# A change to a kernel

A Trainium2 kernel in raw Bass. Each change is traced through the code before it is run; then its result is given, and at the end why.

## The inputs

From the reference program:

~~~python
kernel_name = 'mk_lm_tower_d2_tok_ids768_r4_8aaa90'
~~~

The reference program's inputs, by name, type and shape:

~~~text
x: int32 [8, 512]
L0_tok_wte: float32 [50257, 192]
L0_tok_W_proj: float32 [512, 192]
L0_tok_ln_w: float32 [192]
L0_tok_ln_b: float32 [192]
L0_tok_W_val: float32 [512, 192]
L0_tok_W_out: float32 [192, 512]
L0_tok_trace0: float32 [8, 64, 64]
L0_attn_W_qkv: float32 [192, 576]
L0_attn_W_proj: float32 [192, 192]
L0_attn_b_proj: float32 [192]
L0_attn_proj_mat: float32 [44, 16]
L0_ffn_phi: float32 [192, 64, 1]
L0_ffn_scale: float32 [1]
L0_ffn_w1: float32 [64, 192, 768]
L0_ffn_b1: float32 [64, 768]
L0_ffn_w2: float32 [64, 768, 192]
L0_ffn_b2: float32 [64, 192]
L1_attn_w_qkv: float32 [192, 576]
L1_attn_b_qkv: float32 [576]
L1_attn_w_proj: float32 [192, 192]
L1_attn_b_proj: float32 [192]
L1_ffn_ln1_g: float32 [192]
L1_ffn_ln1_b: float32 [192]
L1_ffn_qkv_w: float32 [192, 576]
L1_ffn_qkv_b: float32 [576]
L1_ffn_proj_w: float32 [192, 192]
L1_ffn_proj_b: float32 [192]
L1_ffn_ln2_g: float32 [192]
L1_ffn_ln2_b: float32 [192]
L1_ffn_gate_w: float32 [192, 8]
L1_ffn_w1: float32 [8, 192, 768]
L1_ffn_b1: float32 [8, 768]
L1_ffn_w2: float32 [8, 768, 192]
L1_ffn_b2: float32 [8, 192]
~~~

## The kernel

This version passes the check below. Parts that the changes do not touch are left out, as marked.

~~~python
import concourse.bass as bass
from concourse import mybir
F32 = mybir.dt.float32
BF16 = mybir.dt.bfloat16
I32 = mybir.dt.int32
U32 = mybir.dt.uint32
ALU = mybir.AluOpType
ACT = mybir.ActivationFunctionType
AX = mybir.AxisListType
RED = bass.bass_isa.ReduceOp
P = 128
B, S, D = 8, 512, 192
T = S // P
NT = B * T
DC = 96
NC = D // DC
TH, TD = 8, 64
NH, HD = 12, 16
NG, HG = 3, 4
NF = 44
NE, HID = 64, 768
NX = 8
# ... lines 23 to 35 left out
RW = HEAD + D
# ... lines 37 to 39 left out
H_AT, X_AT, C_AT = 0, 24576, 49152
# ... lines 41 to 45 left out
        self.arena, self.at, self.end = arena, at, end
# ... lines 47 to 66 left out
    def __init__(self, eng, sem, base=0):
        self.eng, self.sem, self.base, self.n = eng, sem, base, 0
# ... lines 69 to 96 left out
class Signal:
    def __init__(self, nc, name, per=1, credit=0):
        self.sem, self.per, self.credit = SEMS.new(nc, name), per, credit
    def start(self, eng):
        if self.credit:
            eng.sem_inc(self.sem, self.credit)
    def wait(self, eng, b, k):
        eng.wait_ge(self.sem, b * self.per + (k + self.credit))
# ... lines 105 to 115 left out
    m.arena_t = nc.alloc_sbuf_tensor("arena", [P, END // 4], F32)
    m.arena = m.arena_t.ap()
    m.ps = nc.alloc_psum_tensor("ps", [P, 8, 512], F32).ap()
    c = Cut(m.arena, C_AT, R_AT)
    m.H = Cut(m.arena, H_AT, X_AT)(P, [B, T, D])
    m.X = Cut(m.arena, X_AT, C_AT)(P, [B, T, D])
    m.ident = c(P, [P])
    m.identb = c(P, [P], BF16)
    m.ST = c(P, [B, T, 6])
    m.mean = c(P, [B, T])
    m.rstd = c(P, [B, T])
# ... lines 127 to 138 left out
def embed_and_trace(nc, m, io):
# ... lines 140 to 146 left out
    WoT, Wp = w(TD, [TH, D]), w(P, [TH // 2, D])
# ... lines 148 to 151 left out
    shift, zero = w(P, [P]), w(P, [D])
    idx = w(P, [B, T], I32)
    ps = m.ps
    sem = lambda name: SEMS.new(nc, name)
# ... lines 156 to 166 left out
    with nc.Block(no_gpsimd_drain=True) as block:
# ... lines 168 to 179 left out
        def _(pool):
            pool.memset(m.ident, 0.0).then_inc(s_const, 1)
            pool.memset(shift, 0.0).then_inc(s_const, 1)
# ... lines 183 to 191 left out
            pool.tensor_copy(m.identb, m.ident).then_inc(s_const, 1)
# ... lines 193 to 255 left out
        def _(act):
# ... lines 257 to 262 left out
            def part(b):
# ... lines 264 to 266 left out
                act.activation(TS[j], ps[:, j, 0:2 * D].rearrange("p (u d) -> p u d", u=2),
                               ACT.Copy).then_inc(s_ts, 1)
                for c in range(NC):
                    act.wait_ge(s_qt, 2 * b + c + 1)
                    act.activation(QT[:, c, b, :, 1:P + 1], ps[0:DC, 2 + c, :].rearrange("p (t q) -> p t q", t=T),
                                   ACT.Copy).then_inc(s_qtc, 1)
# ... lines 273 to 345 left out
def layer_norm_constants(nc, m, name):
# ... lines 347 to 349 left out
    dm, work, var, mean, rstd = flat(m.wk[0]), flat(m.wk[1]), flat(m.var), flat(m.mean), flat(m.rstd)
# ... lines 351 to 355 left out
    def scalar(act):
        act.wait_ge(s_var, 1)
        act.wait_ge(s_chain, 6)
        act.activation(work, var, ACT.Sqrt, bias=m.eps, scale=1.0 / D).then_inc(s_std, 1)
    return vector, scalar
def linear_attention(nc, m, io):
# ... lines 362 to 364 left out
    R = D - P
    g1 = Cut(m.arena, X_AT, C_AT)
    g2 = Cut(m.arena, R_AT, END)
    Wx = g2(P, [2, 3, GW])
    W, Wp = g2(P, [2, 3 * D]), g2(P, [2, D])
# ... lines 370 to 372 left out
    SQ = [g2(P, [D]) for _ in range(3)]
    MX = g2(P, [B, T])
# ... lines 375 to 381 stand in the diff
    sem = lambda name: SEMS.new(nc, name)
    S1 = lambda n, per=1, credit=1: Signal(nc, f"la_{n}", per, credit)
    ln_v, ln_s = layer_norm_constants(nc, m, "la_ln")
# ... lines 385 to 390 stand in the diff
            pe.matmul(ps[:, base + g, 0:GW], XTs[j][:, 0, t * P:(t + 1) * P], Wx[:, kind, g, :], start=True, stop=False)
        for g in range(2):
# ... lines 393 to 402 left out
    xn, xt, xc, kp, kd, ks = S1("rows_normed"), S1("rows_turned"), S1("rows_turned_copied"), \
        S1("k_products", T, T + 1), S1("k_features", T, 3), S1("k_rows_squared", T, 0)
    s_lk, s_mx, s_gm = (sem(f"la_{n}") for n in ("k_chain", "row_max", "global_max"))
    s_xs = [sem(f"la_turned_rows{j}_stored") for j in range(2)]
    with nc.Block(no_gpsimd_drain=True) as block:
        @block.sync
        def _(sp):
# ... lines 410 to 414 left out
            sp.dma_start(W[0:R, 1, :], io.la_W[P:D, :]).then_inc(s_w, 16)
            sp.dma_start(W[R:P, 1, :], io.la_W[P:D, :]).then_inc(s_w, 16)
            sp.dma_start(Wp[:, 0, :], io.la_Wproj[0:P, :]).then_inc(s_w, 16)
            sp.dma_start(Wp[0:D - P, 1, :], io.la_Wproj[P:D, :]).then_inc(s_w, 16)
            sp.dma_start(Wp[D - P:D - P + 1, 1, :], io.la_b[None, :]).then_inc(s_w, 16)
# ... lines 420 to 442 left out
            pool.wait_ge(s_mx, 1)
            pool.partition_all_reduce(gmax, gmax, P, RED.max).then_inc(s_gm, 1)
# ... lines 445 to 450 stand in the diff
            ln_s(act)
            def copy(b):
                xt.wait(act, b, 1)
# ... lines 454 to 456 left out
                act.activation(XTs[b % 2], ps[:, 4:6, :], ACT.Copy).then_inc(xc.sem, 1)
            def square(b, t):
# ... lines 459 to 484 stand in the diff
                    n = T * b + t
                    seen = features(SLOTS[n % 3])
                    ks.wait(v, b, t + 1)
                    v.tensor_reduce(MX[:, b, t:t + 1], seen, AX.XYZ, ALU.max)
                    link(v.tensor_reduce(dg[n % 3], summed(SQ[n % 3]), AX.X, ALU.add))
# ... lines 490 to 499 stand in the diff
                for g in range(2):
                    at = s * D + g * QW
# ... lines 502 to 514 left out
        def _(pe):
            xt.start(pe)
            kp.start(pe)
            def turn(b):
                xn.wait(pe, b, 1)
# ... lines 520 to 526 stand in the diff
            for s in range(2):
                for g in range(2):
                    pe.matmul(ps[:, 2 * s + g, 0:FH], WT[:, 2 * s + g, 0:P], BD, start=True, stop=True)
# ... lines 530 to 533 left out
            pe.wait_ge(s_wxc, 1)
            for b in range(B):
                xc.wait(pe, b, 1)
# ... lines 537 to 543 stand in the diff
    V17 = [g3(P, [T, NH, HW]) for _ in range(2)]
    KVs = g3(6 * HW, [2, FH])
    vp, vc, ke, k1, kv, kvs, kvt, kvb = S1("v_product", 1, 2), S1("values_copied", 1, 2), S1("k_exp"), S1("k_exp_shifted"), \
        S1("kv_product", 1, 2), S1("kv_copied"), S1("kv_turned"), S1("kv_blocks")
    xl = [sem(f"la_k_rows{j}_loaded") for j in range(2)]
    with nc.Block(no_gpsimd_drain=True) as block:
# ... lines 550 to 557 left out
        def _(act):
            for s in (ke, kvs):
                s.start(act)
            def exp(b):
                keys = KD[:, bass.ds(b, 1), :, :].rearrange("p o t f -> p (o t f)")
                act.activation(keys, keys, ACT.Exp, bias=nstab).then_inc(ke.sem, 1)
            def store(b, j):
                kv.wait(act, b, 1)
                kvt.wait(act, b, 0)
                act.activation(KVs, ps[0:6 * HW, 2 + 2 * j:4 + 2 * j, 0:FH], ACT.Copy).then_inc(kvs.sem, 1)
# ... lines 568 to 576 left out
        def _(v):
# ... lines 578 to 591 left out
            def shift(b):
# ... lines 593 to 657 left out
    RD, OT = [g4(P, [S]) for _ in range(2)], g4(P, [2, S])
    qp, qd, qe, qt, qc = S1("q_products", T, T + 1), S1("q_features", T, 2), S1("q_exp", T, 2), \
        S1("q_turned", T, 2), S1("q_turned_copied", T, 2)
    num, ot, pr, hh = S1("read_out", 2, 3), S1("normalised", 2), S1("projected"), S1("stream_updated")
# ... lines 662 to 666 left out
    with nc.Block(no_gpsimd_drain=True) as block:
# ... lines 668 to 678 left out
        def _(v):
# ... lines 680 to 682 left out
            def chain(b, at, t):
# ... lines 684 to 686 left out
                v.tensor_reduce(mq[j].rearrange("p (g h) -> p g h", g=2), seen, AX.X, ALU.max).then_inc(s_qk, 1)
                v.tensor_reduce(dg[j], summed(SQ[j]), AX.X, ALU.add).then_inc(s_qk, 1)
# ... lines 689 to 693 left out
                v.tensor_tensor(QD[j].rearrange("p (g h f) -> p g h f", g=2, h=6), seen, by_head(dg[j]),
                                ALU.subtract).then_inc(qd.sem, 1)
            def normalise(b, half):
                rows = out_rows(half)
                ri.wait(v, b, half + 1)
                v.tensor_tensor(OT[rows, half, :], ps[rows, 7, :], RD[half][rows], ALU.mult).then_inc(ot.sem, 1)
            def add(b):
                rows = m.H[:, bass.ds(b, 1), :, :].rearrange("p o (a t) d -> p (o a) t d", t=2)
                pr.wait(v, b, 1)
# ... lines 703 to 729 left out
        def _(act):
# ... lines 731 to 733 left out
            def square(b, t):
                qp.wait(act, b, t + 1)
                act.activation(in_groups(SQ[t % 2]), queries(2 * (t % 2)), ACT.Square).then_inc(qs.sem, 1)
# ... lines 737 to 739 left out
            def copy(b, j, t):
                qt.wait(act, b, t + 1)
                act.activation(Q1T[j][:, :, t * P:(t + 1) * P].rearrange("p (g a) q -> p g a q", g=2),
                               ps[0:2 * NF, 4:6, 0:3 * P].rearrange("p g (a q) -> p g a q", a=3),
                               ACT.Identity, bias=little[0:2 * NF]).then_inc(qc.sem, 1)
            def invert(b, half):
                rows = out_rows(half)
                num.wait(act, b, half + 1)
                ot.wait(act, b, half - 1)
                act.activation(RD[half][rows], ps[rows, 6, :], ACT.Ln).then_inc(s_ln, 1)
                act.wait_ge(s_ln, 2 * b + (half + 1))
                act.activation(RD[half][rows], RD[half][rows], ACT.Exp, scale=-1.0).then_inc(ri.sem, 1)
# ... lines 752 to 779 left out
        def _(pe):
# ... lines 781 to 792 left out
            def read_out(b, j, half):
# ... lines 794 to 796 left out
                else:
                    ot.wait(pe, b, 1)
# ... lines 799 to 805 left out
            def project(b):
                ot.wait(pe, b, 2)
                for t in range(T):
                    to = ps[:, 6 + t // 2, t % 2 * D:(t % 2 + 1) * D]
                    pe.matmul(to, OT[:, 0, t * P:(t + 1) * P], Wp[:, 0, :], start=True, stop=False)
                    ins = pe.matmul(to, OT[0:D - P + 1, 1, t * P:(t + 1) * P], Wp[0:D - P + 1, 1, :],
                                    start=False, stop=True)
                ins.then_inc(pr.sem, 1)
# ... lines 814 to 851 left out
def soft_moe(nc, m, io):
    g1 = Cut(m.arena, X_AT, C_AT)
# ... lines 854 to 857 left out
    XB, XT = [g2(P, [T, D]) for _ in range(4)], g2(DC, [NC, S])
# ... lines 859 to 868 left out
    g2.at = shared
    HG = two(P, [HID])
# ... lines 871 to 873 left out
    scale = m.sc[0:DC, 2:3]
    r2, nrm = m.wk[1], m.wk[2]
    ps = m.ps
    sem = lambda name: SEMS.new(nc, name)
# ... lines 878 to 920 left out
    S1 = lambda n: Signal(nc, f"sm_{n}", 1, 2)
    xb, xt, xc, lg, lc, ln, dt, dn, dnc, cx, cc, ct, ctc, xs, xsc = (S1(n) for n in (
# ... lines 923 to 927 left out
    TURNED, LOGITS, LOGITS_T, DISPATCH_T, SLOTS, COMBINE_T = 0, 2, 3, 4, 5, 6
# ... lines 929 to 933 left out
    with nc.Block(no_gpsimd_drain=True) as block:
        @block.vector
        def _(v):
# ... lines 937 to 939 left out
            def norm(b):
                if b > 3:
                    xs.wait(v, b, -3)
                for t in range(T):
                    ins = v.tensor_scalar(XB[b % 4][:, t, :], m.H[:, b, t, :], m.mean[:, b, t:t + 1], r2[:, b, t:t + 1],
                                          ALU.subtract, ALU.mult)
                ins.then_inc(xb.sem, 1)
# ... lines 947 to 955 left out
            def combine_shift(b):
                ln.wait(v, b, 1)
                lp = ps[:, LOGITS_T, 0:T * NE].rearrange("p (t n) -> p t n", t=T)
# ... lines 959 to 980 left out
        def _(act):
# ... lines 982 to 987 left out
            def logits(b):
                lg.wait(act, b, 1)
                ln.wait(act, b, 0)
                mx.wait(act, b, 1)
                act.activation(LT, ps[0:NE, LOGITS, :], ACT.Copy).then_inc(lc.sem, 1)
                dn.wait(act, b, 0)
                act.activation(DT, ps[0:NE, LOGITS, :], ACT.Exp, bias=mt[b % 2], accum_out=rt[b % 2]).then_inc(ex.sem, 1)
# ... lines 995 to 1002 left out
        def _(pe):
# ... lines 1004 to 1014 left out
            def logits(b):
                xc.wait(pe, b, 1)
                ex.wait(pe, b, 0)
                for c in range(NC):
                    ins = pe.matmul(ps[0:NE, LOGITS, :], phi[:, c, :], XT[:, c, :], start=(c == 0), stop=(c == NC - 1))
                ins.then_inc(lg.sem, 1)
# ... lines 1021 to 1173 left out
def quantised_attention(nc, m, io):
# ... lines 1175 to 1177 left out
    half = lambda a: a.rearrange("p b g s -> p b (g s)").bitcast(BF16)[:, :, NG * S:2 * NG * S].rearrange(
        "p b (g s) -> p b g s", g=NG)
# ... lines 1180 to 1186 left out
    after = g2.at
# ... lines 1188 to 1197 left out
    ps = m.ps
    sem = lambda name: SEMS.new(nc, name)
# ... lines 1200 to 1206 left out
    cst, yo, hh, xn = Signal(nc, "sm_combine_staged"), Signal(nc, "sm_mixed", 1, 2), \
# ... lines 1208 to 1213 left out
    with nc.Block(no_gpsimd_drain=True) as block:
# ... lines 1215 to 1254 left out
        def _(v):
# ... lines 1256 to 1288 left out
            for k in range(NP):
# ... lines 1290 to 1292 left out
                mean, rstd, work = (flat(a[:, two, :]) for a in (m.mean, m.rstd, m.wk[1]))
# ... lines 1294 to 1312 left out
        def _(act):
# ... lines 1314 to 1317 left out
            for k in range(NP):
# ... lines 1319 to 1323 left out
                for b in (2 * k, 2 * k + 1):
                    for t in range(T):
                        ins = act.activation(m.X[:, b, t, :], m.H[:, b, t, :], ACT.Identity,
                                             bias=m.wk[2][:, b, t:t + 1], scale=m.rstd[:, b, t:t + 1])
# ... lines 1328 to 1332 left out
    S1 = lambda n, per=1, credit=1: Signal(nc, f"qa_{n}", per, credit)
    tm, xq, xt, xc, qk, ev, vp, vd = S1("x_scaled"), S1("x_rounded"), S1("x_turned"), S1("x_turned_copied"), \
# ... lines 1335 to 1337 left out
    with nc.Block(no_gpsimd_drain=True) as block:
        @block.scalar
        def _(act):
            for s in (tm, xc, ev):
                s.start(act)
            def scale(b):
                xq.wait(act, b, 0)
                act.activation(TMP[:, 0:T * D], batch_of(m.X, b).rearrange("p o t d -> p (o t d)"), ACT.Identity,
                               bias=magic, scale=inv[:, 0:1]).then_inc(tm.sem, 1)
# ... lines 1347 to 1471 left out
    with nc.Block(no_gpsimd_drain=True) as block:
        @block.scalar
        def _(act):
            act.wait_ge(s_one, 16 * HG)
            with act.Fori(0, B // 2) as i:
                for n, (j, src, bias, k) in enumerate(((0, QF, magic, 0), (0, KF, magic_k, 1), (1, QF, magic, 0))):
# ... lines 1478 to 1481 left out
                    act.activation(TM[n % 2], scaled(src, 2 * i + j), ACT.Identity, bias=bias,
                                   scale=inv2[:, k:k + 1]).then_inc(tq.sem, 1)
            rq.wait(act, B // 2, 0)
            for b in range(2):
                act.activation(TM[b][:, 0:T * D], VF[:, b, :, :].rearrange("p t d -> p (t d)"), ACT.Identity, bias=magic,
                               scale=inv2[:, 2:3]).then_inc(s_vt, 1)
# ... lines 1488 to 1521 left out
    with nc.Block(no_gpsimd_drain=True) as block:
# ... lines 1523 to 1578 left out
        def _(act):
# ... lines 1580 to 1582 left out
            for b in range(B):
                for n in range(N1):
                    h, u = n // 2, n % 2
                    nbs.wait(act, b, n + 1)
                    for t in (2 * u, 2 * u + 1):
                        bank = ps[:, 2 * (n % 4) + t % 2, :]
                        ins = act.activation(bank, bank, ACT.Exp, bias=nb[n % 4][:, t % 2:t % 2 + 1],
                                             scale=c_reg, accum_out=RS[:, b, t, at_head(h):at_head(h) + 1])
# ... lines 1591 to 1595 left out
    rows = lambda a: a.rearrange("p b t h -> p (b t) h")
# ... lines 1597 to 1609 left out
    with nc.Block(no_gpsimd_drain=True) as block:
# ... lines 1611 to 1635 left out
        def _(act):
# ... lines 1637 to 1641 left out
            for b in range(2, B):
                act.activation(TV[:, b, :], VF[:, b, :, :].rearrange("p t d -> p (t d)"), ACT.Identity, bias=magic,
                               scale=inv2[:, 2:3]).then_inc(s_vt, 1)
# ... lines 1645 to 1666 left out
    NU = 2 * NH
    st, pe_, rd = Signal(nc, "qa_scores_turned", NU, 3), Signal(nc, "qa_exp", NU, 3), Signal(nc, "qa_p_rounded", NU, 3)
    av, of = Signal(nc, "qa_read_out", NU, NU + 1), Signal(nc, "qa_out_stored", NG, 2)
# ... lines 1670 to 1779 left out
RANK = 2 * D
def routed_attention(nc, m, io):
# ... lines 1782 to 1784 left out
    X, XA, XT2 = [gx(P, [T, D]) for _ in range(2)], [gx(P, [T, RW]) for _ in range(2)], gx(DC, [NC, S])
    gw, lg_, lb_, gb2 = gx(DC, [NC, NX]), gx(P, [D]), gx(P, [D]), gx(DC, [2, NC])
    LG, VM = gx(P, [T, NX]), gx(P, [B * T, NX])
    IX, IF, OH, RK = gx(P, [T, NX], U32), gx(P, [2, T]), gx(P, [2, T, NX]), gx(P, [T, NX])
    MB, before, allb = gx(P, [T + 1, NX], BF16), gx(P, [P], BF16), gx(P, [P], BF16)
# ... lines 1790 to 1803 left out
    Wp, bp = g2(P, [NG, D]), g2(P, [D])
    spare = g2(P, [1])
    mark = g2.at
    XN, XT = g2(P, [T, D]), [g2(DC + 1, [NC, S]) for _ in range(2)]
    QK = [g2(DC, [NC, S]) for _ in range(2)]
    g2.at = max(g2.at, weights_end)
# ... lines 1810 to 1815 left out
    ps, ra = m.ps, m.wk[1]
    parts = io.ra_parts
    sem = lambda name: SEMS.new(nc, name)
# ... lines 1819 to 1821 left out
    to, oq, pr, hh = Signal(nc, "qa_out_scaled", 1, 1), Signal(nc, "qa_out_rounded", 1, 1), \
        Signal(nc, "qa_projected", 1, 2), Signal(nc, "qa_stream_updated", 1, 2)
    S1 = lambda n, per=1, credit=1: Signal(nc, f"ra_{n}", per, credit)
    NU = 2 * NH
    xn, xt, xc, qp, qc, vd = S1("rows_normed"), S1("rows_turned"), S1("rows_turned_copied"), \
# ... lines 1827 to 1836 left out
    def split_maxima(pool, b):
        rows = slice(b * T, (b + 1) * T)
        for k in range(3):
            pool.tensor_copy(BP[:, rows, k, :], M[:, rows, :]).then_inc(s_c, 1)
            pool.wait_ge(s_c, 5 * b + 2 * k + 1)
            if k < 2:
                pool.tensor_tensor(M[:, rows, :], M[:, rows, :], BP[:, rows, k, :], ALU.subtract).then_inc(s_c, 1)
                pool.wait_ge(s_c, 5 * b + 2 * k + 2)
    def turn_parts(pe, b, t, bank):
        at = b % 2 * S + t * P
# ... lines 1847 to 1859 left out
    with nc.Block(no_gpsimd_drain=True) as block:
        @block.vector
        def _(v):
# ... lines 1863 to 1865 left out
            def round_out(b):
                to.wait(v, b, 1)
                pr.wait(v, b, -1)
                v.tensor_scalar(OQ[b % 2], TMP, MAGIC, None, ALU.subtract).then_inc(oq.sem, 1)
            def add(b):
                at = 2 * (b % 2)
                pr.wait(v, b, 1)
# ... lines 1873 to 1880 left out
            def constants(some, part):
                flat = lambda a: a[:, some, :].rearrange("p b t -> p (b t)")
                work, rstd, var, spread = (flat(a) for a in (m.wk[1], m.rstd, m.var, m.wk[2]))
# ... lines 1884 to 1896 left out
            def norm(b):
                xt.wait(v, b, 0)
                for t in range(T):
                    ins = v.tensor_scalar(XN[:, t, :], m.H[:, bass.ds(b, 1), t, :].rearrange("p o d -> p (o d)"),
                                          m.mean[:, bass.ds(b, 1), t], ra[:, bass.ds(b, 1), t],
                                          ALU.subtract, ALU.mult)
                ins.then_inc(xn.sem, 1)
# ... lines 1904 to 1946 left out
        def _(act):
# ... lines 1948 to 1951 left out
            def scaled(b):
                oq.wait(act, b, 0)
                act.activation(TMP, OF[:, b, :, :], ACT.Identity, bias=magic, scale=inv3).then_inc(to.sem, 1)
            def deviation(some, n):
                act.wait_ge(s_v4, n)
                out = m.wk[2][:, some, :]
                if n % 2:
                    act.activation(out, m.var[:, some, :], ACT.Sqrt, bias=m.eps, scale=1.0 / D).then_inc(s_s4, 1)
                else:
                    act.activation(out, out, ACT.Sqrt, bias=m.eps).then_inc(s_s4, 1)
            def turned(b):
                xt.wait(act, b, 1)
                for c in range(NC):
                    ins = act.activation(XT[b % 2][0:DC, c, :], ps[0:DC, banks(b, 0) + c, :], ACT.Identity,
                                         bias=gb[:, 1, c:c + 1], scale=gb[:, 0, c:c + 1])
# ... lines 1967 to 1976 left out
            for b in range(B):
                for k in range(2):
                    act.wait_ge(s_wr[k], 16 * 3 * b + 1)
                for s in range(2 * NC):
# ... lines 1981 to 1986 left out
                    bank = ps[0:DC, banks(b, k) + c, :]
                    act.activation(QK[k][:, c, :], bank, ACT.Copy)
                    act.activation(PT[k][0][:, c, :], bank, ACT.Copy).then_inc(qc.sem, 1)
                for k in range(2):
                    rest.wait(act, b, k + 1)
                    act.activation(PT[k][1], QK[k], ACT.Copy).then_inc(p1.sem, 1)
# ... lines 1993 to 2009 left out
            for u in range(AHEAD // 2):
                act.wait_ge(s_bt, u + 1)
                act.activation(*turned_parts(u, 4 + u), ACT.Copy).then_inc(s_bc, 1)
            act.activation(spare, m.one, ACT.Exp)
        @block.gpsimd
        def _(pool):
            rest.start(pool)
            p2.start(pool)
            pool.memset(Wp, 0.0).then_inc(s_z, 1)
            def split(b):
                for k in range(2):
                    qc.wait(pool, b, 2 * k + 2)
                    pool.tensor_tensor(QK[k], QK[k], PT[k][0], ALU.subtract).then_inc(rest.sem, 1)
                for k in range(2):
                    p1.wait(pool, b, k + 1)
                    pool.tensor_tensor(PT[k][2], QK[k], PT[k][1], ALU.subtract).then_inc(p2.sem, 1)
# ... lines 2026 to 2045 left out
        def _(sp):
# ... lines 2047 to 2058 left out
            for j in range(HG):
                sp.dma_start(Wp[32 * j:32 * j + HD], io.ra_Wproj.rearrange(
                    "(g j d) n -> j d g n", g=NG, j=HG)[j]).then_inc(s_w, 16)
# ... lines 2062 to 2080 left out
        def _(pe):
            for s in (xt, qp, u1, pr):
                s.start(pe)
            def project(b):
                oq.wait(pe, b, 1)
                hh.wait(pe, b, -1)
                for t in range(T):
                    for g in range(NG):
                        ins = pe.matmul(ps[:, 2 * (b % 2) + t // 2, t % 2 * D:(t % 2 + 1) * D],
                                        OQ[b % 2][:, g, t * P:(t + 1) * P], WPb[:, g, :],
                                        start=(g == 0), stop=(g == NG - 1))
                ins.then_inc(pr.sem, 1)
            def turn(b, c, half):
                if c == 0 and half == 0:
                    xn.wait(pe, b, 1)
# ... lines 2096 to 2099 left out
                if c == NC - 1 and half:
                    ins.then_inc(xt.sem, 1)
# ... lines 2102 to 2159 left out
            project(5)
            for n, (piece, *which) in enumerate(pieces(0)):
                piece(*which)
                if n in (7, 15):
                    project(6 + n // 8)
# ... lines 2165 to 2169 left out
    g4 = Cut(m.arena, mark, END)
    PF = [g4(P, [HG, S]) for _ in range(2)]
    OT, OS = g4(P, [NG, S]), g4(P, [NG, S])
# ... lines 2173 to 2179 stand in the diff
    gv, gr, xa, gt, gc, lp, lc, mk, rk, po = SG("var"), SG("rstd"), SG("rows_normed"), SG("rows_turned", 2), \
        SG("rows_turned_copied", 2), SG("logits"), SG("logits_copied"), SG("masks"), SG("ranks"), SG("places")
    s_gl, s_gb, s_hd, s_d, s_e, s_te = (sem(f"ra_gate_{n}") for n in (
        "chain", "rows_scaled", "headers", "gap", "gap_exp", "tile_tables"))
    m.stored = nc.alloc_semaphore("stream_stored")
# ... lines 2185 to 2190 left out
    m.wl = [nc.alloc_semaphore(f"re_weights_loaded{r}") for r in range(NW)]
    xd = io.routed_in
    with nc.Block(no_gpsimd_drain=True) as block:
        @block.sync
        def _(sp):
            def store_stream(sp, p):
                lc.wait(sp, p, 1)
                sp.dma_start(out_rows(p), m.H[:, p, :, :]).then_inc(m.stored, 16)
            load_stacks(sp, 1, 1, sl[1])
            for b in range(2, B):
                prev(sp, st, b // 2, b % 2)
                load_stacks(sp, b, b % 2, sl[b % 2])
                sp.wait_ge(s_bc, b // 2 + 1)
# ... lines 2204 to 2219 left out
        def _(pe):
# ... lines 2221 to 2230 left out
            def project(b, bank, half):
                if half == 0:
                    ot.wait(pe, b, 1)
                elif bank > 5:
                    xx.wait(pe, b, 1)
                for t in range(2):
                    for g in range(NG):
                        q = (2 * half + t) * P
                        ins = pe.matmul(ps[:, bank, t * D:(t + 1) * D], OT[:, g, q:q + P], Wp[:, g, :],
                                        start=(g == 0), stop=(g == NG - 1))
                ins.then_inc(pr.sem, 1)
            def turn_rows(p, c, bank):
                for t in range(T):
                    ins = pe.transpose(ps[0:DC, bank, t * P:(t + 1) * P],
                                       XA[p % 2][:, t, HEAD + c * DC:HEAD + (c + 1) * DC], m.ident)
                ins.then_inc(gt.sem, 1)
            def logits(p, bank):
                gc.wait(pe, p, 2)
                for t in range(T):
                    for c in range(NC):
                        ins = pe.matmul(ps[:, bank, t * NX:(t + 1) * NX], XT2[:, c, t * P:(t + 1) * P], gw[:, c, :],
                                        start=(c == 0), stop=(c == NC - 1))
                ins.then_inc(lp.sem, 1)
            def ranks(p, bank):
                mk.wait(pe, p, 1)
                masks = MB.rearrange("p t x -> p (t x)")
                pe.matmul(ps[:, bank, RANK:RANK + (T + 1) * NX], before, masks, start=True, stop=False)
                for u in range(T):
                    ins = pe.matmul(ps[:, bank, RANK + (u + 1) * NX:RANK + (T + 1) * NX], allb, masks[:, 0:(T - u) * NX],
                                    start=False, stop=(u == T - 1))
                ins.then_inc(rk.sem, 1)
            def batch(b, j, behind, ahead=True):
                for n in range(NS):
# ... lines 2264 to 2272 left out
                    if c == 0:
                        if g == 2:
                            os_.wait(pe, b, 1)
                        elif g == 0:
                            os_.wait(pe, b, -1)
                            if b > 1:
                                lc.wait(pe, b - 2, 1)
                        else:
                            xx.wait(pe, b, 0)
# ... lines 2282 to 2289 left out
                    if b > 1 and n == 3:
                        xx.wait(pe, b - 1, 1)
                        ranks(b - 2, 7 - j)
                    if behind and n in (2, 3):
                        project(b - 1, 7 - j, n - 2)
                    if behind and n == 8:
                        xa.wait(pe, b - 1, 1)
                        os_.wait(pe, b, 2)
                        turn_rows(b - 1, 0, 7 - j)
                    if behind and n == 9:
                        gc.wait(pe, b - 1, 1)
                        turn_rows(b - 1, 1, 7 - j)
                    if behind and n == 11:
                        logits(b - 1, 7 - j)
# ... lines 2304 to 2306 left out
            pe.wait_ge(s_c, 5 * B)
            for k in range(2 * T):
                ins = turn_parts(pe, AHEAD + k // T, k % T, 7)
# ... lines 2310 to 2325 stand in the diff
            def turned_copy(p, c, bank):
                gt.wait(act, p, c + 1)
                lp.wait(act, p, 0)
                act.activation(XT2[:, c, :], ps[0:DC, bank, :], ACT.Identity, bias=gb2[:, 1, c:c + 1],
                               scale=gb2[:, 0, c:c + 1]).then_inc(gc.sem, 1)
# ... lines 2331 to 2338 stand in the diff
                                   ps[:, 2 * (e % 3):2 * (e % 3) + 2, :], ACT.Exp, scale=HD ** -0.5
                                   ).then_inc(ex.sem, 1)
                    if b > 1 and e == 7:
                        gap_exp(b - 2)
# ... lines 2343 to 2351 stand in the diff
                s.start(v)
            v.wait_ge(s_bt, B // 2)
            v.tensor_copy(*turned_parts(B // 2 - 1, 7)).then_inc(s_bc, 1)
            chain, gate = Link(v, s_l3), Link(v, s_gl)
            def add_projection(b, bank=None, last=False):
                rows, bank = X[b % 2], bank or (6 + b % 2,) * 2
                for half in range(2):
# ... lines 2359 to 2366 stand in the diff
                xx.wait(v, b, 2)
                for t in range(T):
                    ins = v.bn_stats(m.ST[:, b, t, :], rows[:, t, :])
                gate(ins)
# ... lines 2371 to 2373 left out
            def norm(p):
                gr.wait(v, p, 1)
                if p > 1:
                    v.wait_ge(s_sc[p % 2], 16 * 2 * T * (p // 2))
                for t in range(T):
                    ins = v.tensor_scalar(XA[p % 2][:, t, HEAD:RW], X[p % 2][:, t, :], mean2[:, t:t + 1],
                                          rstd2[:, t:t + 1], ALU.subtract, ALU.mult)
                ins.then_inc(xa.sem, 1)
            def scale_last():
                p = B - 1
                gt.wait(v, p, 2)
                rows = XA[p % 2][:, :, HEAD:RW]
# ... lines 2386 to 2398 stand in the diff
                    ins = v.max(VM[:, p * T + t, :], LG[:, t, :])
                gate(ins)
                for t in range(T):
                    ins = v.max_index(IX[:, t, :], VM[:, p * T + t, :], LG[:, t, :])
# ... lines 2403 to 2405 left out
                gate(v.tensor_tensor(OH, io8[:, None, None, :].to_broadcast([P, 2, T, NX]),
                                     IF[:, :, :, None].to_broadcast([P, 2, T, NX]), ALU.is_equal))
                v.tensor_tensor(MB[:, 0:T, :], OH[:, 0, :, :], OH[:, 1, :, :], ALU.add).then_inc(mk.sem, 1)
            def read_ranks(p, bank):
                rk.wait(v, p, 1)
                ranks = ps[:, bank, RANK:RANK + (T + 1) * NX].rearrange("p (t x) -> p t x", x=NX)
                gate(v.tensor_tensor(RK, ranks[:, 0:T, :], row0[:, None, :].to_broadcast([P, T, NX]), ALU.add))
                gate(v.tensor_tensor(row0, ranks[:, T, :], row0, ALU.add))
            def places(p):
# ... lines 2415 to 2417 left out
                gate(v.tensor_reduce(IF, OH, AX.X, ALU.add))
# ... lines 2419 to 2421 left out
            for b in range(B):
                j, rows = b % 2, X[b % 2]
                for t in range(T):
                    chain(v.tensor_scalar(rows[:, t, :], m.H[:, b, t, :], m.mean[:, b, t:t + 1], m.rstd[:, b, t:t + 1],
                                          ALU.subtract, ALU.mult))
                chain(v.tensor_tensor(rows, rows, bp[:, None, :].to_broadcast([P, T, D]), ALU.add))
                if b:
                    add_projection(b - 1)
                    constants(b - 1)
                for g in range(NG):
# ... lines 2432 to 2438 stand in the diff
                    v.tensor_scalar(spare, OS[:, g, 0:1], 1.0, None, ALU.mult)
# ... lines 2440 to 2456 stand in the diff
            gate(v.tensor_scalar(CI, CI, 8, None, ALU.logical_shift_right))
            gate(v.tensor_copy(NTE, CI))
            x, y, step = NTE, EA, 1
            while step < NX:
                v.tensor_copy(y[:, 0:step], x[:, 0:step])
                gate(v.tensor_tensor(y[:, step:NX], x[:, step:NX], x[:, 0:NX - step], ALU.add))
                x, y, step = y, (EB if y is EA else EA), 2 * step
            passed = CMP2
            gate(v.tensor_tensor(passed, ioT[:, :, None].to_broadcast([P, NTILE, NX]),
                                 x[:, None, :].to_broadcast([P, NTILE, NX]), ALU.is_ge))
            gate(v.tensor_reduce(TF, passed, AX.X, ALU.add))
            v.tensor_scalar(m.TE, TF, NX - 1.0, None, ALU.min)
            v.tensor_scalar(m.TEf, TF, NX - 1.0, None, ALU.min)
            gate(v.tensor_tensor(passed, passed, NTE[:, None, :].to_broadcast([P, NTILE, NX]), ALU.mult))
            gate(v.tensor_reduce(TG, passed, AX.X, ALU.add))
            gate(v.tensor_tensor(TG, ioT, TG, ALU.subtract))
            gate(v.scalar_tensor_tensor(out=TG, in0=TF, scalar=float(PART), in1=TG, op0=ALU.mult, op1=ALU.add))
            v.tensor_scalar(m.TID, TG, float(NX * PART), None, ALU.min).then_inc(s_te, 1)
        @block.gpsimd
        def _(pool):
            def rstd(p):
                gv.wait(pool, p, 1)
                pool.tensor_tensor(rstd2, var2, half2, ALU.pow).then_inc(gr.sem, 1)
            def scale(p):
# ... lines 2481 to 2486 left out
            def gap(p):
                mk.wait(pool, p, 1)
                pool.tensor_tensor(GD, VM[:, p * T:p * T + T, 1], VM[:, p * T:p * T + T, 0], ALU.subtract).then_inc(s_d, 1)
            def gates(p):
# ... lines 2491 to 2499 left out
                pool.tensor_tensor(head[:, :, 2], G0, head[:, :, 1], ALU.subtract).then_inc(s_hd, 1)
# ... lines 2501 to 2512 left out
            pool.wait_ge(m.padded, 16 * NX)
# ... lines 2514 to 2527 left out
    rows = io.routed_in.rearrange("(n p h) d -> n p h d", p=P, h=2)[bass.ds(at, 1)].rearrange("o p h d -> (o p) h d")
# ... lines 2529 to 2533 left out
def routed_experts(nc, m, io):
    ps, WR, wl = m.ps, m.WR, m.wl
    sem = lambda name: SEMS.new(nc, name)
    w = m.after_rows
    two = lambda shape: [w(P, shape) for _ in range(2)]
    XM, XT, HT, YM = m.XM, two([2, TR]), two([KH, TR]), two([2, D])
# ... lines 2540 to 2545 left out
    xt, xc, hp, gl, yp, yc, yf = S2("rows_turned"), S2("rows_turned_copied"), S2("hidden", 3), S2("gelu", 3), \
# ... lines 2547 to 2549 left out
    with nc.Block(no_gpsimd_drain=True) as block:
# ... lines 2551 to 2577 left out
        def _(pe):
            for s in (xt, hp, yp):
                s.start(pe)
            def turn_rows(n):
                pe.wait_ge(xm[n % 2], 32 * (n // 2 + 1))
                xc.wait(pe, n, 0)
                for c in range(2):
                    for h in range(2):
                        at = c * TR + h * P
                        ins = pe.transpose(ps[:, 0, at:at + P], XM[n % 2][:, h, HEAD + c * P:HEAD + (c + 1) * P], m.ident)
                ins.then_inc(xt.sem, 1)
            def hidden(n):
# ... lines 2590 to 2596 left out
                for i in range(3):
                    for k in (i, i + 3):
                        rows = slice(64 * (k // 3), 64 * (k // 3) + 64)
# ... lines 2600 to 2602 left out
            def out(n):
# ... lines 2604 to 2606 left out
                for h in range(2):
                    for k in range(KH):
                        at = W2_AT + k * D
# ... lines 2610 to 2615 stand in the diff
            for n in range(NTILE):
                if n + 2 < NTILE:
                    turn_rows(n + 2)
# ... lines 2619 to 2622 left out
        def _(act):
            gl.start(act)
            for n in range(NTILE):
                j = n % 2
                yp.wait(act, n, -1)
                for i in range(3):
                    hp.wait(act, n, i + 1)
                    for k in (i, i + 3):
                        at = B1_AT + k
                        ins = act.activation(HT[j][:, k, :], unit(k), ACT.Gelu, bias=WR[n % NW][:, at:at + 1])
                    ins.then_inc(gl.sem, 1)
        @block.vector
        def _(v):
# ... lines 2636 to 2638 left out
            def rows(n):
                xt.wait(v, n, 1)
# ... lines 2641 to 2725 left out
~~~

## The check

Each version is built for the chip and then run in the instruction-level simulator with its race detector on. The run must end, and the outputs must be finite and agree with the reference within bounds. A version can fail by a data race, a semaphore race, a deadlock, NaN or inf, wrong values, a read of memory that it has not written, or a refusal by the build. The simulator fills memory that was never written with NaN and refuses most reads of bytes that still belong to an earlier tile.

## Change 1, to the kernel above

~~~diff
--- before.py
+++ after.py
@@ -375,7 +375,8 @@
     mark = g2.at
     KD = g2(P, [B, T, 2 * FH])
     WT, BD = g1(DC, [4, D]), g1(DC, [FH])
-    XN = g1(P, [T, D + R])
+    XN = [g1(P, [T, D + R]) for _ in range(2)]
+    shift = g1(P, [B, T])
     zrow, mask, little = g1(P, [2 * RW]), g1(2 * NF, [2, HD]), g1(P, [1])
     gmax, nstab = m.sc[:, 0:1], m.sc[:, 1:2]
     ps, xts = m.ps, io.la_xt
@@ -385,6 +386,7 @@
     s_zr = sem("la_fill_zeroed")
     s_tw, s_w, s_bd, s_wx, s_wxc, s_mask = (sem(f"la_{n}") for n in (
         "turned_weights_loaded", "weights_loaded", "zeros_set", "wx_ready", "wx_copied", "mask_set"))
+    s_sh = sem("la_shift_ready")
     half_rows = lambda g: slice(R * g, R * g + R)
     def products(pe, j, t, kind, base, done):
         for g in range(2):
@@ -445,6 +447,7 @@
         @block.scalar
         def _(act):
             xc.start(act)
+            xn.start(act)
             act.wait_ge(s_bd, 1)
             for h in range(3, 6):
                 act.dma_start(BD[h * HD:(h + 1) * HD, h * NF:(h + 1) * NF], io.la_projT).then_inc(s_tw, 16)
@@ -459,26 +462,34 @@
                 n = T * b + t
                 kp.wait(act, b, t + 1)
                 act.activation(in_groups(SQ[n % 3]), queries(SLOTS[n % 3]), ACT.Square).then_inc(ks.sem, 1)
+            def norm(b, tiles):
+                if b > 1 and tiles[0] == 0:
+                    xt.wait(act, b, -1)
+                for t in tiles:
+                    for at, of in ((0, slice(0, D)), (D, slice(P, D))):
+                        w = of.stop - of.start
+                        ins = act.activation(XN[b % 2][:, t, at:at + w], m.H[:, b, t, of], ACT.Identity,
+                                             bias=shift[:, b, t:t + 1], scale=m.rstd[:, b, t:t + 1])
+                if tiles[-1] == T - 1:
+                    ins.then_inc(xn.sem, 1)
+            act.wait_ge(s_sh, 1)
+            norm(0, range(T))
+            norm(1, range(T))
             copy(0)
             for b in range(B):
                 square(b, 0)
-                square(b, 1)
                 if b + 1 < B:
                     copy(b + 1)
+                square(b, 1)
+                if b + 2 < B:
+                    norm(b + 2, (0, 1))
                 square(b, 2)
+                if b + 2 < B:
+                    norm(b + 2, (2, 3))
                 square(b, 3)
         @block.vector
         def _(v):
-            xn.start(v)
             kd.start(v)
-            def norm(b):
-                xt.wait(v, b, 0)
-                for t in range(T):
-                    for at, of in ((0, slice(0, D)), (D, slice(P, D))):
-                        w = of.stop - of.start
-                        ins = v.tensor_scalar(XN[:, t, at:at + w], m.H[:, b, t, of], m.mean[:, b, t:t + 1],
-                                              m.rstd[:, b, t:t + 1], ALU.subtract, ALU.mult)
-                ins.then_inc(xn.sem, 1)
             def batch(b):
                 link = Link(v, s_lk, b * T)
                 for t in range(T):
@@ -490,10 +501,9 @@
                     v.scalar_tensor_tensor(out=KD[:, b, t, :].rearrange("p (g h f) -> p g h f", g=2, h=6),
                                            in0=by_head(dg[n % 3]), scalar=-0.125, in1=seen, op0=ALU.mult, op1=ALU.add
                                            ).then_inc(kd.sem, 1)
-                    if t == 0 and b + 1 < B:
-                        norm(b + 1)
             ln_v(v)
-            norm(0)
+            v.scalar_tensor_tensor(out=shift, in0=m.mean, scalar=-1.0, in1=m.rstd, op0=ALU.mult, op1=ALU.mult
+                                   ).then_inc(s_sh, 1)
             v.wait_ge(s_w, 16 * 6)
             for s in range(2):
                 v.tensor_copy(Wx[:, s, 0:2, 0:QW], W[:, 0, s * D:(s + 1) * D].rearrange("p (g d) -> p g d", g=2))
@@ -520,7 +530,7 @@
                 xc.wait(pe, b, 0)
                 for c in range(2):
                     for t in range(T):
-                        ins = pe.transpose(ps[:, 4 + c, t * P:(t + 1) * P], XN[:, t, c * P:(c + 1) * P], m.ident)
+                        ins = pe.transpose(ps[:, 4 + c, t * P:(t + 1) * P], XN[b % 2][:, t, c * P:(c + 1) * P], m.ident)
                 ins.then_inc(xt.sem, 1)
             turn(0)
             pe.wait_ge(s_tw, 16 * 7)
@@ -537,7 +547,7 @@
                 for t in range(T):
                     kd.wait(pe, b, t - 2)
                     products(pe, b % 2, t, 1, SLOTS[(T * b + t) % 3], kp)
-                    if t == 1 and b + 1 < B:
+                    if t == 0 and b + 1 < B:
                         turn(b + 1)
     HW = HD + 1
     g3 = Cut(m.arena, g2.at, END)
@@ -2173,7 +2183,8 @@
     VT = V.rearrange("p b (t h n) -> p b t h n", t=T, h=NH)
     NS = NG * T
     st, ex, av = S1("scores_turned", 2 * NS, 2 * NS + 1), S1("exp", 2 * NS, 3), S1("read_out", NS, NS + 1)
-    os_, sh, ot, pr, xx = S1("out_copied", NG), S1("sums_placed", NG), S1("out_normalised"), \
+    SH = Signal(nc, "ra_last_groups_normalised", 0, 0)
+    os_, sh, ot, pr, xx = S1("out_copied", NG), SH, S1("out_normalised"), \
         S1("projected", 2), S1("x_stored", 2)
     s_l3 = sem("ra_out_chain")
     SG = lambda n, per=1: Signal(nc, f"ra_gate_{n}", per, 0)
@@ -2310,16 +2321,33 @@
             ins.then_inc(s_bt, 1)
             for b in range(B):
                 batch(b, b % 2, b > 0, b + 1 < B)
+            def keep_busy(n):
+                for _ in range(n):
+                    pe.matmul(ps[:, 5, :], m.ident, m.H[:, 0, :, :].rearrange("p t d -> p (t d)")[:, 0:512], start=True,
+                              stop=True)
             ex.wait(pe, B - 1, 2 * NS)
-            project(B - 1, 7, 0)
-            ranks(B - 2, 5)
-            project(B - 1, 3, 1)
+            sh.wait(pe, B - 1, 1)
+            for g in range(NG):
+                if g == NG - 1:
+                    keep_busy(3)
+                    ot.wait(pe, B - 1, 1)
+                for t in range(T):
+                    ins = pe.matmul(ps[:, t, 0:D], OT[:, g, t * P:(t + 1) * P], Wp[:, g, :], start=(g == 0),
+                                    stop=(g == NG - 1))
+                    if g == NG - 1 and t % 2:
+                        ins.then_inc(pr.sem, 1)
+            ranks(B - 2, 4)
+            keep_busy(4)
             xa.wait(pe, B - 1, 1)
-            turn_rows(B - 1, 0, 0)
-            turn_rows(B - 1, 1, 2)
+            lc.wait(pe, B - 2, 1)
+            turn_rows(B - 1, 0, 6)
+            turn_rows(B - 1, 1, 7)
+            keep_busy(1)
             logits(B - 1, 4)
+            keep_busy(2)
             po.wait(pe, B - 2, 1)
-            ranks(B - 1, 5)
+            ranks(B - 1, 4)
+            keep_busy(15)
         @block.scalar
         def _(act):
             ex.start(act)
@@ -2331,8 +2359,15 @@
             def gap_exp(p):
                 act.wait_ge(s_d, p + 1)
                 act.activation(GD, GD, ACT.Exp).then_inc(s_e, 1)
+            def logits_copy(p, bank):
+                lp.wait(act, p, 1)
+                if p:
+                    mk.wait(act, p - 1, 1)
+                act.activation(LG, ps[:, bank, 0:T * NX].rearrange("p (t n) -> p t n", t=T), ACT.Copy).then_inc(lc.sem, 1)
             for b in range(B):
                 for e in range(2 * NS):
+                    if b > 1 and e == 2:
+                        logits_copy(b - 2, 6 + b % 2)
                     st.wait(act, b, e + 1)
                     av.wait(act, b, e // 2 - 1)
                     act.activation(PF[e // 2 % 2][:, 2 * (e % 2):2 * (e % 2) + 2, :],
@@ -2343,9 +2378,12 @@
                     if b and e in (19, 21):
                         turned_copy(b - 1, e // 2 - 9, 7 - b % 2)
             gap_exp(B - 2)
-            turned_copy(B - 1, 0, 0)
-            turned_copy(B - 1, 1, 2)
+            logits_copy(B - 2, 6 + B % 2)
+            turned_copy(B - 1, 0, 6)
+            turned_copy(B - 1, 1, 7)
+            logits_copy(B - 1, 4)
             gap_exp(B - 1)
+            act.preload_act_table(ACT.Gelu)
         @block.vector
         def _(v):
             for s in (os_, ot, xx):
@@ -2359,8 +2397,9 @@
                     pr.wait(v, b, half + 1)
                     if half and b and not last:
                         read_ranks(b - 1, 6 + b % 2)
-                    v.tensor_tensor(rows[:, 2 * half:2 * half + 2, :],
-                                    ps[:, bank[half], 0:2 * D].rearrange("p (t d) -> p t d", t=2),
+                    made = ps[:, bank[half]:bank[half] + 2, 0:D] if last else \
+                        ps[:, bank[half], 0:2 * D].rearrange("p (t d) -> p t d", t=2)
+                    v.tensor_tensor(rows[:, 2 * half:2 * half + 2, :], made,
                                     rows[:, 2 * half:2 * half + 2, :], ALU.add).then_inc(xx.sem, 1)
                 if b and not last:
                     places(b - 1)
@@ -2386,13 +2425,10 @@
                 v.tensor_tensor(rows, rows, lg_[:, None, :].to_broadcast([P, T, D]), ALU.mult).then_inc(s_gb, 1)
                 v.wait_ge(s_gb, 2 * p + 1)
                 v.tensor_tensor(rows, rows, lb_[:, None, :].to_broadcast([P, T, D]), ALU.add).then_inc(s_gb, 1)
-            def logits(p, bank):
+            def add_stream(p):
                 v.tensor_tensor(m.H[:, p, :, :], m.H[:, p, :, :], X[p % 2], ALU.add)
                 if p == B - 1:
                     scale_last()
-                lp.wait(v, p, 1)
-                v.tensor_scalar(LG, ps[:, bank, 0:T * NX].rearrange("p (t n) -> p t n", t=T), 1.0, None, ALU.mult
-                                ).then_inc(lc.sem, 1)
             def best_two(p):
                 lc.wait(v, p, 1)
                 for t in range(T):
@@ -2432,7 +2468,7 @@
                     if b and g == 1:
                         norm(b - 1)
                     if b and g == 2:
-                        logits(b - 1, 7 - j)
+                        add_stream(b - 1)
                     av.wait(v, b, T * (g + 1))
                     v.tensor_copy(OS[:, g, :], ps[:, 6 + (j + g) % 2, :]).then_inc(os_.sem, 1)
                     os_.wait(v, b, g + 1)
@@ -2440,17 +2476,19 @@
                     chain(v.stream_shuffle(OT[:, g, :], OS[:, g, :], mask=[HD + n % HD for n in range(32)]))
                     chain(v.reciprocal(OT[:, g, :], OT[:, g, :]))
                     ins = v.tensor_tensor(OT[:, g, :], OT[:, g, :], OS[:, g, :], ALU.mult)
+                    if b == B - 1 and g == 1:
+                        ins.then_inc(sh.sem, 1)
                 ins.then_inc(ot.sem, 1)
                 if b:
                     best_two(b - 1)
-            read_ranks(B - 2, 5)
+            read_ranks(B - 2, 4)
             places(B - 2)
-            add_projection(B - 1, (7, 3), True)
+            add_projection(B - 1, (0, 2), True)
             constants(B - 1)
             norm(B - 1)
-            logits(B - 1, 4)
+            add_stream(B - 1)
             best_two(B - 1)
-            read_ranks(B - 1, 5)
+            read_ranks(B - 1, 4)
             places(B - 1)
             gate(v.tensor_tensor(row0, row0, part0, ALU.subtract))
             gate(v.tensor_scalar(CI, row0, TR - 1.0, None, ALU.add))
@@ -2610,6 +2648,9 @@
                         ins = pe.matmul(ps[:, 7, h * D:(h + 1) * D], HT[j][:, k, h * P:(h + 1) * P], wr[:, at:at + D],
                                         start=(k == 0), stop=(k == KH - 1))
                 ins.then_inc(yp.sem, 1)
+            for _ in range(5):
+                pe.matmul(ps[:, 7, :], m.ident, m.H[:, 0, :, :].rearrange("p t d -> p (t d)")[:, 0:512], start=True,
+                          stop=True)
             turn_rows(0)
             turn_rows(1)
             hidden(0)
~~~

### Trace

**1. The hunks, in order.**
- H1: `XN` becomes two buffers in `g1`, and `shift` [P, B, T] is new.
- H2: new semaphore `s_sh`.
- H3, H4: `xn.start` and `norm` move from Vector to Scalar, `copy(b + 1)` moves ahead of `square(b, 1)`, and `xn`, `xt`, `s_sh` are touched.
- H5: Vector writes `shift` after `ln_v(v)`, and its `norm` calls go.
- H6, H7: `turn` reads `XN[b % 2]` and is issued at `t == 0`.
- H8: `sh` becomes a Signal with per 0 and credit 0.
- H9: PE tail. Projection goes to banks 0-3, `ranks` to bank 4, `turn_rows` to banks 6 and 7, `keep_busy` to bank 5.
- H10, H11: the copy of logits into `LG` moves to Scalar (`logits_copy`), and a table preload is added.
- H12 to H15: Vector reads the new banks, `logits` becomes `add_stream`, and `sh` is incremented once.
- H16: five filler matmuls into bank 7 in `routed_experts`.

**2. Space in `g1`.** The region is 49152 − 24576 = 24576 bytes. `WT` is 3072, the two `XN` are 2 × 4 × 256 × 4 = 8192, `shift` is 128, `mask` 128 and `little` 32. `BD` has six blocks of NF = 44 columns, so 1056. `zrow` is 8·RW, and `HEAD` is left out. The known sum is 12608 plus `zrow`, so no total can be formed. Growth is 4224 bytes.

**3. `shift` and `norm` on Scalar.** Vector writes `shift` from `m.mean` and `m.rstd` right after `ln_v(v)`. The removed `norm(0)` read the same two tensors at that position. The last wait inside `ln_v` is left out. Scalar reads `shift` and `m.rstd` only after `act.wait_ge(s_sh, 1)`. The result H·rstd − mean·rstd equals (H − mean)·rstd. `Signal.wait` needs b·per + k + credit, with credit 1 for `xn` and `xt`.
- `xn.wait(pe, b, 1)` needs b + 2, which is the credit plus `norm(0)` to `norm(b)`. All increments come from Scalar.
- `norm(2)` overwrites `XN[0]` after `xt.wait(act, 2, -1)`, value 2, which is `turn(0)` complete. For `norm(7)` the value is 7, `turn(5)`, the last reader of `XN[1]`. The buffer is safe.

**4. A cycle in the new order?** Scalar runs `square(b, 0)` and then `copy(b + 1)`, which needs `turn(b + 1)`. PE issues that after `products(b, 0)`. It needs `norm(b + 1)`, issued in Scalar's trip b − 1 (up front for `norm(1)`), and `xc.wait(pe, b + 1, 0)`, which is `copy(b)`, also earlier. `copy(b + 1)` overwrites `XTs[(b + 1) % 2]`, last read by the products of b − 1. Those precede `turn(b + 1)` on PE, and the Trainium skill (TensorE: Matmul & The Clock Gate) states that matmuls end in program order. The DMA guard in `copy` is left out. No cycle appears.

**5. The `sh` signal.** `sh.wait(pe, 7, 1)` needs 7·0 + 1 + 0 = 1, and the single increment is on the b = 7, g = 1 product. Vector is FIFO, so `OT[:, 0]` and `OT[:, 1]` are done, and g = 2 waits on `ot`. Any other use of `sh` would be in omitted lines. Banks 0-3 and 5 last held scores, and `ex.wait(pe, 7, 2 * NS)` shows that Scalar has read them. Each projection group owns one bank, so the `start` flags do not interfere. `pr` is incremented at t = 1 and t = 3 of g = 2. Half 0 reads banks 0-1 while PE writes banks 2-3, so the banks are disjoint.

**6. `logits_copy` in the loop.** NS = 12. PE writes `logits(p, 7 - j)` in batch p + 1. For p = 0, j = 1 and the bank is 6. Scalar reads `6 + b % 2` at b = 2, also 6. For p = 5 the bank is 7 on both sides.
- The next PE write to that bank is batch b's read-out at g = 0, guarded by `lc.wait(pe, b - 2, 1)`.
- That wait needs Scalar at e = 2, which needs `av.wait(act, b, -1)` for e = 0 and 1, a value from batch b − 1.
- `LG` is protected by `mk.wait(act, p - 1, 1)`.
- Vector's `best_two(b - 1)` at the end of trip b now waits for Scalar at trip b + 1, e = 2. The scores for e = 0, 1 depend on omitted PE lines 2264 to 2272.
- Does PE's g = 0 need Vector past that point? `os_.wait(pe, b + 1, -1)` is an earlier copy. `project` at n = 2 needs `ot(b)`, incremented before `best_two`.

No cycle shows in the printed lines.

**7. Vector's read-out against the logits bank.** Batch p + 1 uses banks `6 + (j + g) % 2`, so g = 1 shares bank 7 − j with the logits, and `os_.wait(pe, b, 2)` at n = 8 clears it. At g = 2 Vector reads bank 6 + j. In the next batch Vector touches the logits bank only after `av`, which follows `lc`. Scalar and Vector do not meet in one bank here.

**8. Tail, `LG`.** `logits_copy(6, 6)` waits for `mk` ≥ 6, `best_two(5)`. It follows all exps and `gap_exp(6)`. That call runs `act.wait_ge(s_d, 7)`, p + 1 with p = 6, which needs Pool's `gap(6)`. `gap(6)` runs `mk.wait(pool, 6, 1)`, and `mk` comes from `SG` with per 1 and credit 0, so the value is 7. The seventh increment of `mk` is the last line of `best_two(6)`.

**9. Following that chain.** `best_two(6)` opens with `lc.wait(v, 6, 1)`, value 7. `lc` is now incremented only in `logits_copy` on Scalar. The loop calls it for b = 2 to 7, so p = 0 to 5, giving `lc` = 6. The seventh increment is `logits_copy(B - 2, 6 + B % 2)`, which stands after `gap_exp(B - 2)` in Scalar's stream. The dependencies are:
- Scalar waits in `gap_exp(6)` for `s_d` ≥ 7.
- Pool waits in `gap(6)` for `mk` ≥ 7.
- Vector waits in `best_two(6)` for `lc` ≥ 7.
- `lc` = 7 needs Scalar to pass `gap_exp(6)`.

Is there another source of `s_d`? The printed increment is the one in `gap`, one per p. The loop's `gap_exp(b - 2)` at e = 7 needs `s_d` ≥ b − 1, so `gap(b - 2)`, which fits one count per batch with no credit. In the loop the copy (e = 2) precedes the exp (e = 7) for the same p. In the tail the two are reversed. Before the change Vector raised `lc` itself at g = 2, so `gap_exp(6)` had no such dependence. The cycle is closed.

**10. Remaining places.**
- `ranks(6, 4)` needs `mk` ≥ 7 too, so PE stops there, and everything later in the tail is unreachable. That includes bank 4's reuse by `logits(7, 4)` and `ranks(7, 4)`.
- `keep_busy` reads `m.H[:, 0]`, which Vector wrote in `add_stream(0)` before `sh` and `ot`. It has 512 fp32 columns, one bank, fp32 on both operands.
- H16 writes bank 7 before any `out(n)`.
- Whether the builder accepts `preload_act_table` the Trainium skill does not say.

**11. Weighing.** The cycle of step 9 holds on every schedule and rests on printed waits. Earlier failures are only possible: `g1` space or the preload at build time, or a race through omitted lines in linear attention, such as `OT[:, 0]` covered by order alone or `MB` reuse. None of these shows in the printed code. The forecast is a hang in the tail of `routed_attention`.

Verdict before the run: it deadlocks (chance of passing: 3 in 100).

### Result

The version failed with a data race.

~~~text
RaceCondition: Single-core race (core 0)
READ(arena) without proper synchronization with prior op WRITE(arena) which is DVE instruction #1692, but this READ is only synchronized with DVE instructions through #1687. The current op is SDMA packets on HWDGE queue of SP (qSPDynamicHW) engines 0,1,2,3,4,5,6,7,8,9,10,11,12,13,14,15 (#517 on engine 0).
Prior Instruction I-15466 : DVE TensorTensor out=[dt.float32@arena_set:[[51968, 128], [1, 768]]] in=[dt.float32@arena_set:[[51968, 128], [1, 768]], dt.float32@arena_set+6144:[[51968, 128], [1, 768]]] op=AluOpType.add 
Current Instruction I-13085 :  SP DMACopy wait:S[ra_gate_logits_copied]>=1 out=[dt.float32@out_0_dram_set:[[768, 128], [1, 768]]] in=[dt.float32@arena_set:[[51968, 128], [1, 768]]] queue=qSPDynamicHW mode=Copy oob_is_err=True cce_op=AluOpType.bypass single_packet=False ant_dge_precooked=True  update:S[stream_stored]+=16
~~~

## Trying a fix

The message has SP's store, an HWDGE DMA, reading 768 words per partition of `m.H` against DVE's add I-15466, number 1692. The read is synchronized with DVE only through 1687. `store_stream` waits only for `lc` ("ra_gate_logits_copied" >= 1, so p = 0). Vector used to raise `lc` after the `m.H` add in its own stream. H11 and H13 moved that increment to Scalar's `logits_copy`, which waits for `lp` and `mk` of p - 1, never for `add_stream(p)`. The repair chosen here is to signal the add itself. A semaphore on that add restores the earlier dependence; waiting for `mk` would tie the store to Scalar's next trip. The same move leaves the tail cycle of step 9: `gap_exp(B - 2)` needs `best_two(B - 2)`, which needs the copy standing behind it. The copy has to come first, as in the loop.

~~~diff
--- before.py
+++ after.py
@@ -2193,4 +2193,5 @@
     s_gl, s_gb, s_hd, s_d, s_e, s_te = (sem(f"ra_gate_{n}") for n in (
         "chain", "rows_scaled", "headers", "gap", "gap_exp", "tile_tables"))
+    added = SG("stream_added")
     m.stored = nc.alloc_semaphore("stream_stored")
     out_rows = lambda b: io.out[b * S:(b + 1) * S].rearrange("(p t) d -> p t d", t=T)
@@ -2206,5 +2207,5 @@
         def _(sp):
             def store_stream(sp, p):
-                lc.wait(sp, p, 1)
+                added.wait(sp, p, 1)
                 sp.dma_start(out_rows(p), m.H[:, p, :, :]).then_inc(m.stored, 16)
             load_stacks(sp, 1, 1, sl[1])
@@ -2378,6 +2379,6 @@
                     if b and e in (19, 21):
                         turned_copy(b - 1, e // 2 - 9, 7 - b % 2)
+            logits_copy(B - 2, 6 + B % 2)
             gap_exp(B - 2)
-            logits_copy(B - 2, 6 + B % 2)
             turned_copy(B - 1, 0, 6)
             turned_copy(B - 1, 1, 7)
@@ -2427,5 +2428,5 @@
                 v.tensor_tensor(rows, rows, lb_[:, None, :].to_broadcast([P, T, D]), ALU.add).then_inc(s_gb, 1)
             def add_stream(p):
-                v.tensor_tensor(m.H[:, p, :, :], m.H[:, p, :, :], X[p % 2], ALU.add)
+                v.tensor_tensor(m.H[:, p, :, :], m.H[:, p, :, :], X[p % 2], ALU.add).then_inc(added.sem, 1)
                 if p == B - 1:
                     scale_last()
~~~

`added` has per 1 and credit 0, so store p waits for p + 1 and exactly that add has completed. Scalar now raises `lc` to 7 before it waits for `s_d`, which opens the tail cycle. Risks are one more semaphore, left-out SP, Pool or Vector lines that leaned on `lc` for other ordering, and a tail hazard that the early stop hid. The printed tail orders banks 4, 6 and 7, so a pass is likely. Chance of passing: 77 in 100.

The patched version passed the check.

The run confirms the two edits together; the patched version was not run on a chip. The patch cures the race by signalling the add itself, and gives up no part of the change for one more semaphore. No run tested the tail swap alone, and no run showed the hang; that cycle rests on the code. "H11 and H13 moved that increment" is off: the increment of `lc` in `logits_copy` arrives in H10, and H13 removes Vector's.

## Why change 1 failed

Before the change Vector raised `lc` from the `LG` copy issued after the add, and the Trainium skill (PSUM — Partial Sum Buffer) states that VectorE's queue is strict FIFO. That order protected the store.

The rule that decides comes from the message and from the Trainium skill (Trainium Architecture — The Big Picture): engines synchronize only through semaphores. A chip is exposed too, since the store may take rows from before the add; no run shows how often.

The trace in hindsight. No step visited `store_stream`. Step 6 followed two waiters on `lc`, PE's `lc.wait(pe, b - 2, 1)` and Vector's `best_two`, and step 9 wrote "`lc` is now incremented only in `logits_copy` on Scalar". Both treated `lc` as meaning only that the logits were copied, though the printed wait in `store_stream` is a third use. For p = 0 the chain to `lc` runs through `lp`, `gc` and `gt` to PE's `os_.wait(pe, b, 2)`, so it reaches Vector only as far as the g = 1 copy, before the add at g = 2.

Step 11's "None of these shows in the printed code" confined possible races to omitted lines. This one is printed and arises at p = 0, long before the tail at p = 6. Step 11 also placed `MB` in linear attention; it belongs to `routed_attention`, as does the `OT` that step 5 followed. The counts of steps 8 and 9 (7, 7, 7) hold, but the race stopped the run first. The patched version has the tail copy ahead of `gap_exp(B - 2)`, so its pass does not show whether the old order hangs.

To carry over. When a semaphore's increment moves to another engine, list every wait on that semaphore, DMA queues included, and check for each whether it relied on earlier reads or writes of the old engine that the new increment no longer follows. A fault late in the program does not settle the forecast until those early waits are traced.
